# A change to a kernel

A Trainium2 kernel in raw Bass. Each change is traced through the code before it is run; then its result is given, and at the end why.

## The inputs

From the reference program:

~~~python
kernel_name = 'mk_adaln_attn_ffn_d1_seqx_r4_e64c4a'
~~~

The reference program's inputs, by name, type and shape:

~~~text
x: float32 [4, 512, 512]
fside_BxSxS_0: float32 [4, 512, 512]
cond_512: float32 [4, 128]
L0_cond_w: float32 [512]
L0_cond_u: float32 [512]
L0_attn_W_in: float32 [512, 512]
L0_attn_b_in: float32 [512]
L0_attn_W_decay: float32 [512, 512]
L0_attn_b_decay: float32 [512]
L0_attn_W_gate: float32 [512, 512]
L0_attn_b_gate: float32 [512]
L0_attn_W_out: float32 [512, 512]
L0_attn_b_out: float32 [512]
L0_attn_decay_bias: float32 [512]
L0_cond2_w: float32 [512]
L0_cond2_u: float32 [512]
L0_ffn_Wg: float32 [512, 8]
L0_ffn_w1: float32 [8, 512, 2048]
L0_ffn_w2: float32 [8, 2048, 512]
~~~

## The kernel

This version passes the check below. Parts that the changes do not touch are left out, as marked.

~~~python
from contextlib import ExitStack
import math
import concourse.bass as bass
from concourse import mybir
F32 = mybir.dt.float32
F32R = mybir.dt.float32r
BF16 = mybir.dt.bfloat16
I32 = mybir.dt.int32
U32 = mybir.dt.uint32
ALU = mybir.AluOpType
ACT = mybir.ActivationFunctionType
AX = mybir.AxisListType
P = 128
B, T, C = 4, 512, 512
CT = C // P
TT = T // P
NE, DFF, TOPK = 8, 2048, 2
CAP = math.ceil(1.25 * B * T * TOPK / NE)
ST = CAP // P
ROW = C + NE + 1
NO_TOKEN = 1 << 20
CAPV, DEN_MIN = 30.0, 1e-8
MD2_MIN = 1e-10
FT = DFF // P
FC = 4
NC = FT // FC
W1C, W2C, U1C, U2C, BIN, BGATE, BOUT, BDEC, DBIAS = range(9)
GATE_TILES = [(m, e) for m in range(3) for e in range(CT)]
IN_PSUM = 4
Z_COPIES = len(GATE_TILES) - IN_PSUM
UNITS = [(c, b, p) for c, b in ((0, 0), (0, 1), (1, 0), (0, 2), (1, 1), (0, 3), (1, 2), (1, 3)) for p in range(2)]
RATIO_BUFFER = {(0, 0): 0, (0, 1): 1, (1, 0): 0, (0, 2): 0, (1, 1): 1, (0, 3): 1, (1, 2): 0, (1, 3): 0}
def unit_no(c, b, p):
    return UNITS.index((c, b, p))
class Steps:
    def __init__(self, eng, sem, base):
        self.eng, self.sem, self.base, self.n = eng, sem, base, 0
    def mark(self, ins):
        ins.then_inc(self.sem, 1)
        self.n += 1
    def wait(self):
        self.eng.wait_ge(self.sem, self.base + self.n)
    def do(self, ins):
        self.mark(ins)
        self.wait()
def build_program(nc, x, fside, cond, w1c, u1c, W_in, b_in, W_decay, b_decay, W_gate, b_gate,
                  W_out, b_out, decay_bias, w2c, u2c, Wg, w1, w2, out):
    slots = nc.dram_tensor("slots", ((NE + 1) * CAP, ROW), F32, kind="Internal").ap()
    out_rows = out.rearrange("b t c -> (b t) c")
    with ExitStack() as ctx:
        def sb(name, shape, dt=F32):
            return ctx.enter_context(nc.sbuf_tensor(name, shape, dt))
# ... lines 53 to 55 left out
        with ExitStack() as early:
            cond_buffers = [early.enter_context(nc.sbuf_tensor(name, [P, 2, CT, T], F32)) for name in ("kT", "ek", "ekv")]
# ... lines 58 to 60 left out
        load_sems = [ctx.enter_context(nc.semaphore(name)) for name in (
            "weights_in", "rows_in", "w1_high", "w1_low", "w2_high", "w2_low",
            *(f"first_rows_in_{i}" for i in range(ST - 1)))]
        count_sem = ctx.enter_context(nc.semaphore("count_done"))
# ... lines 65 to 72 left out
        def _(sp):
            first["sync"](sp)
            second["sync"](sp)
        @block.gpsimd
        def _(pool):
            first["gpsimd"](pool)
            second["gpsimd"](pool)
        @block.tensor
        def _(pe):
            first["tensor"](pe)
            second["tensor"](pe)
        @block.scalar
        def _(act):
            first["scalar"](act)
            second["scalar"](act)
        @block.vector
        def _(dve):
            first["vector"](dve)
            second["vector"](dve)
def load_chunk(sp, sem, raw1, raw2, w1, w2, e, c):
    hidden = slice(c * FC * P, (c + 1) * FC * P)
    sp.dma_start(raw1, w1[bass.ds(e, 1), :, hidden].rearrange("o (t p) f -> p (o t) f", p=P)).then_inc(sem, 16)
    sp.dma_start(raw2, w2[bass.ds(e, 1), hidden, :].rearrange("o (t p) n -> p (o t) n", p=P)).then_inc(sem, 16)
def first_pieces(place0):
    raw1, raw2, w1h, w1l, w2h, w2l = place0
    return ([(raw1[:, 0, :, n * P:(n + 1) * P], w1h[:, n], w1l[:, n], 0) for n in range(2)] +
            [(raw2[:, 0, 0], w2h[:, 0], w2l[:, 0], 1)])
def conditioning_and_routing(nc, ctx, phase, ident, counts, s_count, rows, cond_buffers, place0, load_sems,
# ... lines 101 to 103 left out
    def sb(name, shape, dt=F32):
        return phase.enter_context(nc.sbuf_tensor(name, shape, dt))
    def ps(name, shape, dt=F32):
        return phase.enter_context(nc.psum_tensor(name, shape, dt))
    def sem(name):
        return ctx.enter_context(nc.semaphore(name))
    lower = sb("lower", [P, P], BF16)
    ones = sb("ones", [P, P], BF16)
# ... lines 112 to 150 left out
    carry = sb("carry", [P, NE], BF16)
# ... lines 152 to 169 left out
    ps_count = ps_small[:, 64:72]
# ... lines 171 to 194 left out
    s_ev_x2, s_ev_r2, s_logit = sem("x2_rows_ready"), sem("r2_rows_ready"), sem("logits_done")
    s_route, s_shift, s_pexp, s_sel, s_pos, s_dest = (
        sem("route_steps"), sem("shift_ready"), sem("prob_exp"), sem("sel_ready"), sem("pos_done"), sem("dest_ready"))
    SETUP_MD2 = 20
    N_V = 9
    N_VEC = N_V + 1
    ROUTE_STEPS = 15 + 2 * TT
    REC_STEPS = 1 + CT
    vec_cond = z_gate[:, 0, :]
    vec_rows = z_gate[0:N_V * CT, 1, 0:P]
    def col(b, c, ct):
        at = b * (2 * CT) + c * CT + ct
        return slice(at, at + 1)
    def sync_program(sp):
        def load_f(b):
            sp.dma_start(f_rows[:], fside[b].rearrange("(i p) c -> p i c", p=P)).then_inc(s_f_in, 16)
        def load_x(b):
            sp.dma_start(x_rows, x[b].rearrange("(i p) c -> p i c", p=P)).then_inc(s_x_in, 16)
        def store(b):
            sp.wait_ge(s_ev_x2, TT * (b + 1))
            sp.dma_start(out_rows[b * T:(b + 1) * T].rearrange("(i p) c -> p i c", p=P), x_rows).then_inc(s_x2_out, 16)
        def load_w(n):
            sp.dma_start(wm[:, n], (W_in, W_decay, W_gate, W_out)[n].rearrange("(t p) n -> p t n", p=P)).then_inc(s_w, 16)
        def clear_slots(first, last):
            for e in range(first, last):
                sp.dma_start(slots[e * CAP:(e + 1) * CAP, :].rearrange("(p i) c -> p i c", i=ST),
                             r2_rows[:, 0:1, :].to_broadcast([P, ST, ROW])).then_inc(s_init, 16)
# ... lines 222 to 255 left out
    def gpsimd_program(pool):
# ... lines 257 to 268 left out
        setup.mark(g.iota(token_no[:], [[P, B * TT]], base=0, channel_multiplier=1))
        g.memset(carry[:], 0.0).then_inc(s_consts, 1)
        def ek_products(b, p):
            pool.wait_ge(s_ek, 2 * b + p + 1)
            g.tensor_tensor(ekv[:, b % 2, 2 * p], ek[:, b % 2, 2 * p], kT[:, b % 2, 2 * p], ALU.mult)
            g.tensor_tensor(ekv[:, b % 2, 2 * p + 1], ek[:, b % 2, 2 * p + 1], kT[:, b % 2, 2 * p + 1],
                            ALU.mult).then_inc(s_ekv, 1)
        def products(u):
            c, b, p = UNITS[u]
            pool.wait_ge(s_euk, u + 1)
            g.tensor_tensor(eukv[:, p, 0], euk[:, p, 0], kT[:, b % 2, 2 * p], ALU.mult)
            g.tensor_tensor(eukv[:, p, 1], euk[:, p, 1], kT[:, b % 2, 2 * p + 1], ALU.mult).then_inc(s_eukv, 1)
        def own_add(u):
            r = u % 2
            pool.wait_ge(s_num, 2 * u + 2)
            pool.wait_ge(s_eukv, u + 1)
            pool.dma_start(sums[r][:, :, 0], eukv[:, r], accum_op=ALU.add).then_inc(s_own[r], 16)
        def newton(u):
            r = u % 2
            pool.wait_ge(s_rec, u + 1)
            for i in range(2):
                g.tensor_tensor(sums[r][:, i, 1], sums[r][:, i, 1], euk[:, r, i], ALU.mult)
            pool.wait_ge(s_own[r], 16 * (u // 2 + 1))
            for i in range(2):
                last = g.tensor_tensor(sums[r][:, i, 0], sums[r][:, i, 0], euk[:, r, i], ALU.mult)
            last.then_inc(s_newton, 1)
        def dispatch(b, first, last):
            pool.wait_ge(s_dest, b + 1)
            pool.wait_ge(s_init, 16 * NE)
            pool.wait_ge(s_disp, 16)
            for i in range(first, last):
                pool.wait_ge(s_ev_r2, TT * b + i + 1)
                for k in range(TOPK):
                    pool.indirect_dma_start(
                        out=slots, out_offset=bass.IndirectOffsetOnAxis(ap=dest[:, b % 2, k, i:i + 1], axis=0),
                        in_=rows_of(b)[:, i, :], in_offset=None, bounds_check=NE * CAP - 1, oob_is_err=False,
                    ).then_inc(s_disp, 16)
# ... lines 306 to 374 left out
    def tensor_program(pe):
        pe.wait_ge(s_pool_setup, 8)
        def vec_turn():
            pe.wait_ge(s_vec, 16 * N_VEC)
            nc.tensor.transpose(ps_small[:, 0:N_V * CT], vec_rows, ident[0:N_V * CT, 0:N_V * CT]).then_inc(s_vt, 1)
        def transpose_f(b, ct):
            if ct == 0:
                pe.wait_ge(s_f_in if b else s_f_half, 16 * (b + 1))
            if b == 0 and ct == CT // 2:
                pe.wait_ge(s_f_in, 16)
            if b > 0 or ct > 0:
                pe.wait_ge(s_k, CT * b + ct)
            for i in range(TT):
                last = nc.tensor.transpose(ps_f[:, i * P:(i + 1) * P], f_rows[:, i, ct * P:(ct + 1) * P], ident[:])
            last.then_inc(s_f_tp, 1)
        def transpose_x(b, ct):
            if ct == 0:
                pe.wait_ge(s_x_in, 16 * (b + 1))
                if b >= 2:
                    pe.wait_ge(s_x2, CT * (b - 2) + 2)
            if b > 0 or ct > 0:
                pe.wait_ge(s_xT, CT * b + ct)
            for i in range(TT):
                last = nc.tensor.transpose(ps_x[:, i * P:(i + 1) * P], x_rows[:, i, ct * P:(ct + 1) * P], ident[:])
            last.then_inc(s_x_tp, 1)
        def gate_begin(k):
            if k == 0:
                pe.wait_ge(s_r1_half, 1)
            m, e = GATE_TILES[k]
            for dt in range(2):
                nc.tensor.matmul(ps_mm[:, k % 3, :], wm[:, m, dt, e * P:(e + 1) * P], ratio_of(0, 0)[:, dt],
                                 start=(dt == 0), stop=False)
# ... lines 407 to 436 left out
        def x2_row(b, i):
            if i == 0:
                pe.wait_ge(s_x2, CT * (b + 1))
                if b >= 1:
                    pe.wait_ge(s_ev_r2, TT * b)
            elif b < B - 1:
                pe.wait_ge(s_ev_x2, TT * b + i)
            elif i >= 2:
                pe.wait_ge(s_ev_x2, TT * b + i - 1)
            for ct in range(CT):
                last = nc.tensor.transpose(x2_bank(b, i)[:, ct * P:(ct + 1) * P], xT[:, b % 2, ct, i * P:(i + 1) * P], ident[:])
            last.then_inc(s_to_x2, 1)
        def r2_row(b, i):
            if i == 0:
                pe.wait_ge(s_r2, b + 1)
                pe.wait_ge(s_ev_x2, TT * (b + 1))
            else:
                pe.wait_ge(s_ev_r2, TT * b + i)
            for ct in range(CT):
                last = nc.tensor.transpose(r2_bank(b, i)[:, ct * P:(ct + 1) * P], sig[:, ct, i * P:(i + 1) * P], ident[:])
            last.then_inc(s_to_r2, 1)
        def project_tile(e):
            b = B - 1
            for dt in range(CT):
                if e == 0:
                    pe.wait_ge(s_y, CT * b + dt + 1)
                    pe.wait_ge(s_gates, CT * B)
                last = nc.tensor.matmul(bank(e), wm[:, 3, dt, e * P:(e + 1) * P], z_gate[:, dt, :],
                                        start=(dt == 0), stop=(dt == CT - 1))
            last.then_inc(s_wo, 1)
        def logits_tile(ct):
            if ct == 0:
                pe.wait_ge(s_num, 2 * len(UNITS))
            pe.wait_ge(s_r2, B + ct)
            if ct == 0:
                nc.tensor.matmul(last_logit.rearrange("p i e -> p (i e)"), ident[:], zeros[:], start=True, stop=False)
            for i in range(TT):
                last = nc.tensor.matmul(last_logit[:, i, :], sig[:, ct, i * P:(i + 1) * P], wg[:, ct, :],
                                        start=False, stop=(ct == CT - 1 and i == TT - 1))
            if ct == CT - 1:
                last.then_inc(s_logit, 1)
        def r2_tile(ct):
            if ct == 0:
                pe.wait_ge(s_x2, CT * (B - 1) + 2)
                pe.wait_ge(s_ev_x2, TT * (B - 1))
                pe.wait_ge(s_ev_r2, TT * (B - 1))
                pe.wait_ge(s_k, CT * B)
            pe.wait_ge(s_r2, B + ct)
            for i in range(TT):
                last = nc.tensor.transpose(r2_bank(B - 1, i)[:, ct * P:(ct + 1) * P], sig[:, ct, i * P:(i + 1) * P], ident[:])
                if ct == CT - 1:
                    last.then_inc(s_to_r2, 1)
        def logits(b):
            pe.wait_ge(s_r2, b + 1)
            if b >= 1:
                pe.wait_ge(s_dest, b)
            for i in range(TT):
                for ct in range(CT):
                    last = nc.tensor.matmul(ps_logit[:, i, :], sig[:, ct, i * P:(i + 1) * P], wg[:, ct, :],
                                            start=(ct == 0), stop=(ct == CT - 1))
            last.then_inc(s_logit, 1)
        def places(b):
            pe.wait_ge(s_sel, b + 1)
            for i in range(TT):
                nc.tensor.matmul(ps_pos[:, i, :], lower[:], sel[:, i, :], start=True, stop=False)
                for j in range(i):
                    nc.tensor.matmul(ps_pos[:, i, :], ones[:], sel[:, j, :], start=False, stop=False)
                last = nc.tensor.matmul(ps_pos[:, i, :], ones[:], carry[:], start=False, stop=True)
            last.then_inc(s_pos, 1)
        transpose_f(0, 0)
# ... lines 507 to 619 left out
        logits(2)
        r2_row(2, 1)
        project_tile(0)
        project_tile(1)
        places(2)
        r2_row(2, 2)
        project_tile(2)
        r2_row(2, 3)
        project_tile(3)
        logits_tile(0)
        logits_tile(1)
        logits_tile(2)
        logits_tile(3)
        r2_tile(0)
        r2_tile(1)
        places(3)
        r2_tile(2)
        r2_tile(3)
        x2_row(3, 0)
        x2_row(3, 1)
        x2_row(3, 2)
        x2_row(3, 3)
        pe.wait_ge(s_dest, B)
        nc.tensor.matmul(ps_count, ones[:], carry[:], start=True, stop=True).then_inc(s_count, 1)
    def scalar_program(act):
        a = nc.scalar
        def f_tile(b, ct):
            act.wait_ge(s_f_tp, CT * b + ct + 1)
            if b >= 2 and ct % 2 == 0:
                act.wait_ge(s_bwd, 2 * (unit_no(1, b - 2, ct // 2) + 1))
                act.wait_ge(s_eukv, unit_no(1, b - 2, ct // 2) + 1)
            a.activation(ek[:, b % 2, ct], ps_f[:], ACT.Relu, scale=-1.0, bias=cap_k[:])
            a.activation(kT[:, b % 2, ct], ps_f[:], ACT.Copy).then_inc(s_k, 1)
        def ek_exp(b, p):
            act.wait_ge(s_k, CT * b + 2 * p + 2)
            pair = ek[:, b % 2, 2 * p:2 * p + 2]
            a.activation(pair, pair, ACT.Exp, scale=-1.0, bias=cap_k[:]).then_inc(s_ek, 1)
        def own(u):
            c, b, p = UNITS[u]
            act.wait_ge(s_k, CT * b + 2 * p + 2)
            if u >= 2:
                act.wait_ge(s_newton, u - 1)
            for i in range(2):
                ct = 2 * p + i
                a.activation(euk[:, p, i], kT[:, b % 2, ct], ACT.Relu, scale=-1.0,
                             bias=cap_u[:, c, ct:ct + 1]).then_inc(s_capped, 1)
            for i in range(2):
                act.wait_ge(s_capped, 2 * u + i + 1)
                last = a.activation(euk[:, p, i], euk[:, p, i], ACT.Exp, scale=-1.0, bias=own_bias[:, col(b, c, 2 * p + i)])
            last.then_inc(s_euk, 1)
        def first_sums(u):
            c, b, p = UNITS[u]
            for i in range(2):
                act.wait_ge(s_bwd, 2 * u + i + 1)
                a.activation(sums[p][:, i, :, 0], sums[p][:, i, :, 0], ACT.Copy,
                             scale=inv_md2[:, col(b, c, 2 * p + i)]).then_inc(s_first, 1)
        def first_reciprocal(u):
            r = u % 2
            act.wait_ge(s_den, u + 1)
            act.wait_ge(s_eukv, u + 1)
            a.activation(euk[:, r], sums[r][:, :, 1], ACT.Ln).then_inc(s_ln, 1)
            act.wait_ge(s_ln, u + 1)
            a.activation(euk[:, r], euk[:, r], ACT.Exp, scale=-1.0).then_inc(s_rec, 1)
        def copy_x(b, ct):
            act.wait_ge(s_x_tp, CT * b + ct + 1)
            if b >= 2 and ct == 0:
                act.wait_ge(s_sig2, b - 1)
            a.activation(xT[:, b % 2, ct], ps_x[:], ACT.Copy).then_inc(s_xT, 1)
        def gate_source(k):
            m, e = GATE_TILES[k]
            return (z_in, z_dec, z_gate)[m], (vec[:, BIN, e:e + 1], bdec[:, e:e + 1], vec[:, BGATE, e:e + 1])[m], e
        def gate_sum(b, k):
            if k == 0 and b >= 1:
                act.wait_ge(s_wo, CT * b)
            z, bias, e = gate_source(k)
            act.wait_ge(s_mm, 12 * b + k + 1)
            a.activation(z[:, e], ps_mm[:, k % 3, :], ACT.Identity, bias=bias).then_inc(s_z, 1)
        def gate_inputs(b):
            act.wait_ge(s_z, Z_COPIES * b + CT)
            a.activation(z_in[:], z_in[:], ACT.Silu)
            act.wait_ge(s_z, Z_COPIES * (b + 1))
            a.activation(z_dec[:], z_dec[:], ACT.Sigmoid).then_inc(s_dec, 1)
        def gate_sigmoid(b, k):
            z, bias, e = gate_source(k)
            act.wait_ge(s_mm, 12 * b + k + 1)
            a.activation(z[:, e], ps_mm[:, k % 3, :], ACT.Sigmoid, bias=bias).then_inc(s_gates, 1)
        def sigmoid_x(b):
            act.wait_ge(s_xT, CT * (b + 1))
            if b >= 1:
                act.wait_ge(s_r1, b)
            if b >= 2:
                act.wait_ge(s_to_r2, TT * (b - 1))
                act.wait_ge(s_logit, b - 1)
            a.activation(sig[:], xT[:, b % 2], ACT.Sigmoid).then_inc(s_sig1, 1)
        def sigmoid_x2(b):
            act.wait_ge(s_x2, CT * (b + 1))
            act.wait_ge(s_r1, b + 2)
            a.activation(sig[:], xT[:, b % 2], ACT.Sigmoid).then_inc(s_sig2, 1)
        def sigmoid_tile(ct):
            act.wait_ge(s_x2, CT * (B - 1) + ct + 1)
            if ct == 0:
                act.wait_ge(s_r1, B)
                act.wait_ge(s_to_r2, TT * (B - 1))
                act.wait_ge(s_logit, B - 1)
            a.activation(sig[:, ct], xT[:, (B - 1) % 2, ct], ACT.Sigmoid).then_inc(s_sig2, 1)
        def exponentials():
            act.preload_act_table_set("natural_log_exp_and_others")
        def x2_row(b, i):
            if i == 0:
                act.wait_ge(s_x_tp, CT * min(b + 2, B))
                act.wait_ge(s_x2_out, 16 * b)
            act.wait_ge(s_to_x2, TT * b + i + 1)
            a.activation(x_rows[:, i], x2_bank(b, i), ACT.Copy).then_inc(s_ev_x2, 1)
        def r2_row(b, i):
            if i == 0:
                act.wait_ge(s_init, 16 * NE)
                act.wait_ge(s_disp, 16 * (1 + TT * TOPK * min(b, B - 2)))
            act.wait_ge(s_to_r2, TT * b + i + 1)
            a.activation(rows_of(b)[:, i, 0:C], r2_bank(b, i), ACT.Copy).then_inc(s_ev_r2, 1)
        def probabilities(b):
            act.wait_ge(s_shift, b + 1)
            a.activation(pe_[:], pe_[:], ACT.Exp).then_inc(s_pexp, 1)
        setup = Steps(act, s_setup_a, 0)
        def ew_exp():
            act.wait_ge(s_setup_v, 3)
            setup.do(a.activation(ew[:], vec[:, W1C:W2C + 1, :], ACT.Exp))
            setup.do(a.activation(ew[:], ew[:], ACT.Exp, scale=-1.0))
        def tf_exp():
            act.wait_ge(s_setup_v, 6)
            setup.do(a.activation(tf[:], tf[:], ACT.Exp, scale=-1.0))
        def ownb():
            act.wait_ge(s_setup_v, SETUP_MD2)
            setup.do(a.activation(own_bias[:, 0:B * 2 * CT], one_md2[:], ACT.Ln))
            a.activation(own_bias[:], own_bias[:], ACT.Identity, scale=-1.0, bias=cap_k[:]).then_inc(s_consts, 1)
        act.preload_act_table_set("natural_log_exp_and_others")
        act.dma_start(vec_cond[:], cond.rearrange("b d -> (b d)").partition_broadcast(P)).then_inc(s_vec, 16)
# ... lines 756 to 954 left out
        for raw, high, _, which in first_pieces(place0):
            a.activation(high, raw, ACT.Copy).then_inc(load_sems[2 + 2 * which], 1)
        probabilities(3)
        r2_row(3, 0)
# ... lines 959 to 965 left out
    def vector_program(dve):
# ... lines 967 to 1000 left out
        def backward(u):
            c, b, p = UNITS[u]
            if c == 0:
                dve.wait_ge(s_ekv, 2 * b + p + 1)
            if u >= 2:
                dve.wait_ge(s_ratio, u - 1)
            for i in range(2):
                ct = 2 * p + i
                v.tensor_tensor_scan(sums[p][:, i, 1, ::-1], d0(b, c, ct, T), ek[:, b % 2, ct, ::-1], 0.0, ALU.mult, ALU.add)
                v.tensor_tensor_scan(sums[p][:, i, 0, ::-1], d0(b, c, ct, T), ekv[:, b % 2, ct, ::-1], 0.0,
                                     ALU.mult, ALU.add).then_inc(s_bwd, 1)
        def fold(u):
            c, b, p = UNITS[u]
            for i in range(2):
                dve.wait_ge(s_first, 2 * u + i + 1)
                for n in (1, 0):
                    s = sums[p][:, i, n]
                    v.tensor_tensor_scan(s[:, 1:T], d0(b, c, 2 * p + i, T - 1), s[:, 1:T], s[:, 0:1], ALU.mult,
                                         ALU.add).then_inc((s_num, s_scan)[n], 1)
        def complete(u):
            c, b, p = UNITS[u]
            dve.wait_ge(s_scan, 2 * u + 2)
            dve.wait_ge(s_euk, u + 1)
            v.tensor_tensor(sums[p][:, :, 1], sums[p][:, :, 1], euk[:, p], ALU.add).then_inc(s_added, 1)
            dve.wait_ge(s_added, u + 1)
            for i in range(2):
                last = v.tensor_scalar(sums[p][:, i, 1], sums[p][:, i, 1], den_min[:, col(b, c, 2 * p + i)], None, ALU.max)
            last.then_inc(s_den, 1)
        def ratio(u):
            c, b, p = UNITS[u]
            dve.wait_ge(s_newton, u + 1)
            if p == 0 and c == 0 and b >= 2:
                dve.wait_ge(s_r2, b - 1)
            if p == 0 and c == 1 and b < B - 1:
                dve.wait_ge(s_mm, 12 * (b + 1))
            if p == 0 and c == 1 and b == B - 1:
                dve.wait_ge(s_r2, b)
            v.scalar_tensor_tensor(out=ratio_of(c, b)[:, 2 * p:2 * p + 2], in0=sums[p][:, :, 1], scalar=2.0, in1=sums[p][:, :, 0],
                                   op0=ALU.subtract, op1=ALU.mult).then_inc(s_ratio, 1)
        def first_half():
            dve.wait_ge(s_sig1, 1)
            dve.wait_ge(s_ratio, unit_no(0, 0, 0) + 1)
            v.scalar_tensor_tensor(out=ratio_of(0, 0)[:, 0:2], in0=ratio_of(0, 0)[:, 0:2], scalar=neg_scale[:, 0:1],
                                   in1=sig[:, 0:2], op0=ALU.mult, op1=ALU.mult).then_inc(s_r1_half, 1)
        def first_out(b):
            dve.wait_ge(s_sig1, b + 1)
            dve.wait_ge(s_ratio, unit_no(0, b, 1) + 1)
            part = slice(2 if b == 0 else 0, CT)
            v.scalar_tensor_tensor(out=ratio_of(0, b)[:, part], in0=ratio_of(0, b)[:, part], scalar=neg_scale[:, b:b + 1],
                                   in1=sig[:, part], op0=ALU.mult, op1=ALU.mult).then_inc(s_r1, 1)
        def decay_inputs(b):
            dve.wait_ge(s_dec, b + 1)
            v.scalar_tensor_tensor(out=z_in[:], in0=z_dec[:], scalar=1.0, in1=z_in[:],
                                   op0=ALU.subtract, op1=ALU.mult).then_inc(s_rec_steps, 1)
        def states(b):
            dve.wait_ge(s_rec_steps, REC_STEPS * b + 1)
            for e in range(CT):
                v.tensor_tensor_scan(z_in[:, e], z_dec[:, e], z_in[:, e], 0.0, ALU.mult, ALU.subtract).then_inc(s_rec_steps, 1)
        def products_y(b):
            for e in range(CT):
                dve.wait_ge(s_rec_steps, REC_STEPS * b + 2 + e)
                dve.wait_ge(s_gates, CT * b + e + 1)
                v.tensor_tensor(z_gate[:, e], z_gate[:, e], z_in[:, e], ALU.mult).then_inc(s_y, 1)
        def residual(b):
            for e in range(CT):
                dve.wait_ge(s_wo, CT * b + e + 1)
                v.scalar_tensor_tensor(out=xT[:, b % 2, e], in0=bank(e), scalar=vec[:, BOUT, e:e + 1],
                                       in1=xT[:, b % 2, e], op0=ALU.add, op1=ALU.add).then_inc(s_x2, 1)
        def second_out(b):
            dve.wait_ge(s_sig2, b + 1)
            dve.wait_ge(s_ratio, unit_no(1, b, 1) + 1)
            v.scalar_tensor_tensor(out=sig[:], in0=ratio_of(1, b), scalar=neg_scale[:, b:b + 1], in1=sig[:],
                                   op0=ALU.mult, op1=ALU.mult).then_inc(s_r2, 1)
        def residual_tile(e):
            b = B - 1
            dve.wait_ge(s_wo, CT * b + e + 1)
            v.scalar_tensor_tensor(out=xT[:, b % 2, e], in0=bank(e), scalar=vec[:, BOUT, e:e + 1],
                                   in1=xT[:, b % 2, e], op0=ALU.add, op1=ALU.add).then_inc(s_x2, 1)
        def second_out_tile(ct):
            b = B - 1
            dve.wait_ge(s_sig2, B + ct)
            dve.wait_ge(s_ratio, unit_no(1, b, ct // 2) + 1)
            v.scalar_tensor_tensor(out=sig[:, ct], in0=ratio_of(1, b)[:, ct], scalar=neg_scale[:, b:b + 1], in1=sig[:, ct],
                                   op0=ALU.mult, op1=ALU.mult).then_inc(s_r2, 1)
# ... lines 1085 to 1103 left out
        def place(b, st):
# ... lines 1105 to 1117 left out
            for k in range(TOPK):
                st.mark(v.tensor_tensor(slot_t[:, k], slot_f[:], oh[:, k], ALU.mult))
            st.mark(v.tensor_tensor(carry[:], carry[:], sel_sum[:], ALU.add))
            st.wait()
            st.do(v.tensor_reduce(dest_f[:], slot_t[:], AX.X, ALU.add))
            v.tensor_tensor(dest[:, b % 2], dest_f[:], top_f[:], ALU.add).then_inc(s_dest, 1)
            assert st.n == ROUTE_STEPS, st.n
        dve.wait_ge(s_pool_setup, 8)
# ... lines 1126 to 1223 left out
        residual_tile(2)
        second_out_tile(0)
        second_out_tile(1)
        residual_tile(3)
        second_out_tile(2)
        second_out_tile(3)
        select(3, routing[3])
        def first_low(n):
            raw, high, low, which = first_pieces(place0)[n]
            dve.wait_ge(load_sems[2 + 2 * which], n + 1 if which == 0 else 1)
            v.tensor_tensor(low, raw, high.bitcast(F32), ALU.subtract).then_inc(load_sems[3 + 2 * which], 1)
        first_low(0)
        place(3, routing[3])
        dve.wait_ge(s_count, 1)
        v.tensor_scalar(counts[:], ps_count, 1.0, float(CAP), ALU.max, ALU.min).then_inc(s_count, 1)
        dve.wait_ge(s_count, 2)
        first_low(1)
        first_low(2)
    return {"sync": sync_program, "gpsimd": gpsimd_program, "tensor": tensor_program,
            "scalar": scalar_program, "vector": vector_program}
def experts(nc, ctx, ident, counts, rows, s_count, place0, load_sems, slots, out_rows, w1, w2):
    def sb(name, shape, dt=F32):
        return ctx.enter_context(nc.sbuf_tensor(name, shape, dt))
    def ps(name, shape, dt=F32):
        return ctx.enter_context(nc.psum_tensor(name, shape, dt))
    def sem(name):
        return ctx.enter_context(nc.semaphore(name))
    raw1, raw2, w1h, w1l, w2h, w2l = place0
    xh, xl = sb("xh", [P, CT, CAP], F32R), sb("xl", [P, CT, CAP], F32R)
    next_xh, next_xl = sb("next_xh", [P, CT, CAP], F32R), sb("next_xl", [P, CT, CAP], F32R)
    hh, hl = sb("hh", [P, 2, CAP], F32R), sb("hl", [P, 2, CAP], F32R)
    y = sb("y", [P, ST, C])
    gate, next_gate = sb("gate", [P, ST]), sb("next_gate", [P, ST])
    token, next_token = sb("token", [P, ST], U32), sb("next_token", [P, ST], U32)
    ps_h = ps("ps_h", [P, 2, 512])
    ps_t = ps("ps_t", [P, CT, P])
    ps_y = ps("ps_y", [P, ST, C])
    s_w, s_rows, s_wh1, s_wl1, s_wh2, s_wl2 = load_sems[:6]
    s_first_rows = load_sems[6:]
    s_next, s_next_gate, s_next_token = sem("next_rows_in"), sem("next_gate_ready"), sem("next_token_ready")
    s_tp, s_xh, s_xl = sem("rows_transposed2"), sem("x_high"), sem("x_low")
    s_h, s_hh, s_hl, s_f = sem("hidden_done"), sem("hidden_high"), sem("hidden_low"), sem("hidden_used")
    s_cur_h, s_cur_l = sem("x_high_current"), sem("x_low_current")
    s_ya, s_yv = sem("y_even"), sem("y_odd")
    s_gate, s_token, s_add = sem("gate_ready"), sem("token_ready"), sem("rows_added")
    s_y0, s_h0 = sem("y_cleared"), sem("hidden_cleared")
    s_out = {i: sem(f"output_tile_{i}_done") for i in (2, 3, 4, 0)}
    WIDE = 512
    HALF = CAP // 2
    WIDTHS = range(2 * P, CAP + 1, P // 4)
    TURN_FROM = 2
    EVEN_ORDER, ODD_ORDER = (2, 4, 0), (3, 1)
    Y_EVEN, Y_ODD = len(EVEN_ORDER), len(ODD_ORDER)
    def weights(sp, e, c, parity):
        load_chunk(sp, s_w, raw1[:, parity], raw2[:, parity], w1, w2, e, c)
    def first_turned(i):
        return ps_y[:, i, :].rearrange("p (t q) -> p t q", q=P)
    def hidden_part(wide, j, k):
        return (k, k * HALF, (k + 1) * HALF) if wide else (j, 0, WIDE)
    def sync_program(sp):
        def chunk(e, c):
            sp.wait_ge(s_wl2, 16 * e + (4 * c + 4))
            sp.nop(nofuse=True)
            sp.wait_ge(s_w, 128 * e + 32 * (c + 2))
            sp.nop(nofuse=True)
            weights(sp, e + (c + 2) // NC, (c + 2) % NC, c % 2)
        def next_rows(e):
            sp.wait_ge(s_tp, ST * (e + 1))
            sp.nop(nofuse=True)
            sp.wait_ge(s_next_gate, e + 1)
            sp.nop(nofuse=True)
            sp.wait_ge(s_next_token, e + 1)
            sp.nop(nofuse=True)
            sp.dma_start(rows[:], slots[bass.ds(e * CAP + CAP, CAP)].rearrange("(i p) c -> p i c", p=P)).then_inc(s_next, 16)
        def expert(e, last):
            if not last:
                next_rows(e)
            for c in range(NC - 2 if last else NC):
                chunk(e, c)
# ... lines 1303 to 1305 left out
        with sp.Fori(1, NE - 1) as e:
            expert(e, False)
        expert(NE - 1, True)
        sp.wait_ge(s_w, 32 * NE * NC)
        sp.sem_inc(s_w, 32)
        sp.wait_ge(s_next, 16 * (NE - 1))
    def gpsimd_program(pool):
        g = nc.gpsimd
        for s in s_first_rows:
            pool.wait_ge(s, 16)
        pool.wait_ge(s_rows, 16)
        g.tensor_copy(next_token[:], rows[:, :, C + NE:ROW].bitcast(U32).rearrange("p i o -> p (i o)")).then_inc(s_next_token, 1)
        pool.wait_ge(s_wl1, 2)
        pool.wait_ge(s_wl2, 1)
        g.memset(y[:], 0.0).then_inc(s_y0, 1)
        def expert(e, first, last=False):
            pool.wait_ge(s_next_token, e + 1)
            if not first:
                pool.wait_ge(s_add, 16 * ST * e)
            pool.nop(nofuse=True)
            g.tensor_copy(token[:], next_token[:]).then_inc(s_token, 1)
            pool.wait_ge(s_token, e + 1)
            if not last:
                pool.wait_ge(s_next, 16 * (e + 1))
                pool.nop(nofuse=True)
                g.tensor_copy(next_token[:], rows[:, :, C + NE:ROW].bitcast(U32).rearrange("p i o -> p (i o)")).then_inc(s_next_token, 1)
            pool.wait_ge(s_y0, 1)
            for i in (*range(2, ST), 0, 1):
                if i % 2 == 0:
                    pool.wait_ge(s_ya, Y_EVEN * (e + 1) + EVEN_ORDER.index(i) + 1)
                else:
                    pool.wait_ge(s_yv, Y_ODD * (e + 1) + ODD_ORDER.index(i) + 1)
                pool.nop(nofuse=True)
                pool.indirect_dma_start(
                    out=out_rows, out_offset=bass.IndirectOffsetOnAxis(ap=token[:, i:i + 1], axis=0),
                    in_=y[:, i, :], in_offset=None, bounds_check=B * T - 1, oob_is_err=False,
                    compute_op=ALU.add).then_inc(s_add, 16)
        expert(0, True)
        with pool.Fori(1, NE - 1) as e:
            expert(e, False)
        expert(NE - 1, False, True)
        pool.wait_ge(s_add, 16 * ST * NE)
    def tensor_program(pe):
        def first_turn(i):
            pe.wait_ge(s_first_rows[i] if i < ST - 1 else s_rows, 16)
            for ct in range(CT):
                last = nc.tensor.transpose(first_turned(i)[:, ct, :], rows[:, i, ct * P:(ct + 1) * P], ident[:])
            last.then_inc(s_tp, 1)
        def turn(e, i):
            pe.wait_ge(s_next, 16 * (e + 1))
            pe.wait_ge(s_xl, ST * (e + 1) + i)
            for ct in range(CT):
                last = nc.tensor.transpose(ps_t[:, ct, :], rows[:, i, ct * P:(ct + 1) * P], ident[:])
            last.then_inc(s_tp, 1)
        def turn_one_of(e, q, first, last):
            if last == first + 1:
                if first < ST:
                    turn(e, first)
                else:
                    pe.nop(nofuse=True)
                return
            middle = (first + last) // 2
            with pe.If(q < TURN_FROM + middle):
                turn_one_of(e, q, first, middle)
            with pe.Else():
                turn_one_of(e, q, middle, last)
        def up(hidden, j, count):
            def products(n):
                wide = n > WIDE
                for k in range(2 if wide else 1):
                    if wide:
                        pe.wait_ge(s_hl, 2 * hidden + (k + 1))
                    else:
                        pe.wait_ge(s_hl, 2 * hidden)
                    bank, lo, hi = hidden_part(wide, j, k)
                    hi = min(hi, n)
                    o = ps_h[:, bank, 0:hi - lo]
                    for dt in range(CT):
                        nc.tensor.matmul(o, w1h[:, j, dt, :], xh[:, dt, lo:hi], start=(dt == 0), stop=False)
                        nc.tensor.matmul(o, w1h[:, j, dt, :], xl[:, dt, lo:hi], start=False, stop=False)
                        last = nc.tensor.matmul(o, w1l[:, j, dt, :], xh[:, dt, lo:hi], start=False, stop=(dt == CT - 1))
                    last.then_inc(s_h, 1 if wide else 2)
            def choose(widths):
                if len(widths) == 1:
                    products(widths[0])
                    return
                middle = (len(widths) - 1) // 2
                with pe.If(count < widths[middle] + 1):
                    choose(widths[:middle + 1])
                with pe.Else():
                    choose(widths[middle + 1:])
            pe.wait_ge(s_wl1, hidden + 1)
            choose(WIDTHS)
        def down(hidden, j, count, first=False, last=False):
            def slot_tile(i):
                tok = slice(i * P, (i + 1) * P)
                nc.tensor.matmul(ps_y[:, i, :], hh[:, j, tok], w2h[:, j], start=first, stop=False)
                nc.tensor.matmul(ps_y[:, i, :], hl[:, j, tok], w2h[:, j], start=False, stop=False)
                return nc.tensor.matmul(ps_y[:, i, :], hh[:, j, tok], w2l[:, j], start=False, stop=last)
            pe.wait_ge(s_wl2, hidden + 1)
            pe.wait_ge(s_hl, 2 * hidden + 4)
            for i in range(2, ST):
                with pe.If(count > i * P):
                    done = slot_tile(i)
                    if last:
                        done.then_inc(s_out[i], 1)
                if last:
                    with pe.Else():
                        pe.sem_inc(s_out[i], 1)
            done = slot_tile(0)
            if last:
                done.then_inc(s_out[0], 1)
            slot_tile(1).then_inc(s_f, 1)
        pe.sem_inc(s_f, 2)
        pe.wait_ge(s_count, 2)
        pe.wait_ge(s_wl1, 2)
        pe.wait_ge(s_wl2, 1)
        for n in range(30):
            nc.tensor.matmul(ps_t[:].rearrange("p t q -> p (t q)"), w1h[:, 0, n % CT], w2h[:, 0], start=True, stop=True)
        for i in range(ST):
            first_turn(i)
        with pe.Fori(0, NE) as e:
            count = pe.value_load(counts[0:1, bass.ds(e, 1)], min_val=1, max_val=CAP)
            pe.wait_ge(s_cur_h, e + 1)
            pe.wait_ge(s_cur_l, e + 1)
            pe.wait_ge(s_hl, 2 * FT * e + 2)
            pe.nop(nofuse=True)
            with pe.Fori(0, FT // 2) as q:
                at = e * FT + q * 2
                up(at, 0, count)
                with pe.If(q > 0):
                    down(at - 1, 1, count)
                up(at + 1, 1, count)
                with pe.If(q < 1):
                    pe.wait_ge(s_ya, Y_EVEN * (e + 1))
                    pe.wait_ge(s_yv, Y_ODD * (e + 1))
                    down(at, 0, count, first=True)
                with pe.Else():
                    down(at, 0, count)
                with pe.If(q < TURN_FROM):
                    pe.nop(nofuse=True)
                with pe.Else():
                    with pe.If(e < NE - 1):
                        turn_one_of(e, q, 0, ST + 1)
            down(e * FT + (FT - 1), 1, count, last=True)
    def by_width(eng, e, body):
        count = eng.value_load(counts[0:1, bass.ds(e, 1)], min_val=1, max_val=CAP)
        with eng.If(count < WIDE + 1):
            body(False)
        with eng.Else():
            body(True)
    def tile_no(i):
        return nc.s_assert_within(i, 0, ST - 1, skip_runtime_bounds_check_because=(
            "the branch around it is taken from the first tile's turn on"))
    def turned_before(j):
        return {0: (-(1 + TURN_FROM // 2) - 1, 2), 2: (-TURN_FROM, 1)}.get(j)
    def scalar_program(act):
        a = nc.scalar
        def token_high(e, i):
            act.wait_ge(s_tp, ST * (e + 1) + i + 1)
            a.activation(next_xh[:, :, bass.ds(i * P, P)], ps_t[:], ACT.Copy).then_inc(s_xh, 1)
        def split(e, c, j):
            hidden = e * FT + c * FC + j
            if j == 2:
                act.wait_ge(s_w, 128 * e + 32 * c + 64)
            a.activation(w1h[:, j % 2], raw1[:, bass.ds((c + j // 2) % 2, 1), :, (j + 2) % FC * P:((j + 2) % FC + 1) * P]
                         .rearrange("p o t q -> p (o t) q"), ACT.Copy).then_inc(s_wh1, 1)
            act.wait_ge(s_f, hidden + 2)
            a.activation(w2h[:, (j + 1) % 2], raw2[:, bass.ds((c + (j + 1) // FC) % 2, 1), (j + 1) % FC]
                         .rearrange("p o n -> p (o n)"), ACT.Copy).then_inc(s_wh2, 1)
        act.sem_inc(s_ya, Y_EVEN)
        act.wait_ge(s_count, 2)
        for i in range(ST):
            act.wait_ge(s_tp, i + 1)
            a.activation(xh[:, :, i * P:(i + 1) * P], first_turned(i), ACT.Copy).then_inc(s_xh, 1)
        act.sem_inc(s_cur_h, 1)
        with act.Fori(0, NE) as e:
            def body(wide):
                with act.Fori(0, NC) as c:
                    for j in range(FC):
                        hidden = e * FT + c * FC + j
                        if turned_before(j):
                            more, start = turned_before(j)
                            with act.If(c > start - 1):
                                with act.If(e < NE - 1):
                                    token_high(e, tile_no(c * 2 + more))
                        act.wait_ge(s_f, hidden + 1)
                        for k in range(2 if wide else 1):
                            bank, lo, hi = hidden_part(wide, j % 2, k)
                            act.wait_ge(s_h, 2 * hidden + (k + 1 if wide else 2))
                            a.activation(hh[:, j % 2, lo:hi], ps_h[:, bank, 0:hi - lo], ACT.Relu).then_inc(s_hh, 1 if wide else 2)
                        if j == FC - 1:
                            with act.If(c > NC - 2):
                                with act.If(e < NE - 1):
                                    act.wait_ge(s_xh, ST * (e + 2))
                                    a.activation(xh[:], next_xh[:], ACT.Copy).then_inc(s_cur_h, 1)
                                    split(e, c, j)
                            with act.Else():
                                split(e, c, j)
                        else:
                            split(e, c, j)
                act.wait_ge(s_gate, e + 1)
                act.wait_ge(s_y0, 1)
                act.wait_ge(s_token, e + 1)
                for i in EVEN_ORDER if wide else (2, 0):
                    act.wait_ge(s_out[i], e + 1)
                    a.activation(y[:, i], ps_y[:, i, :], ACT.Copy, scale=gate[:, i:i + 1]).then_inc(
                        s_ya, 2 if i == 2 and not wide else 1)
            by_width(act, e, body)
    def vector_program(dve):
        v = nc.vector
        def token_low(e, i):
            dve.wait_ge(s_xh, ST * (e + 1) + i + 1)
            v.tensor_tensor(next_xl[:, :, bass.ds(i * P, P)], ps_t[:],
                            next_xh[:, :, bass.ds(i * P, P)].bitcast(F32), ALU.subtract).then_inc(s_xl, 1)
        def split(e, c, j):
            hidden = e * FT + c * FC + j
            dve.wait_ge(s_wh1, hidden + 3)
            v.tensor_tensor(w1l[:, j % 2], raw1[:, bass.ds((c + j // 2) % 2, 1), :, (j + 2) % FC * P:((j + 2) % FC + 1) * P]
                            .rearrange("p o t q -> p (o t) q"), w1h[:, j % 2].bitcast(F32), ALU.subtract).then_inc(s_wl1, 1)
            dve.wait_ge(s_wh2, hidden + 2)
            v.tensor_tensor(w2l[:, (j + 1) % 2], raw2[:, bass.ds((c + (j + 1) // FC) % 2, 1), (j + 1) % FC]
                            .rearrange("p o n -> p (o n)"), w2h[:, (j + 1) % 2].bitcast(F32), ALU.subtract).then_inc(s_wl2, 1)
        dve.sem_inc(s_hl, 2)
        dve.sem_inc(s_yv, Y_ODD)
        v.memset(ps_h[:], 0.0).then_inc(s_h0, 1)
        for i in range(ST):
# ... lines 1533 to 1536 left out
        dve.wait_ge(s_xl, ST)
        dve.sem_inc(s_cur_l, 1)
        for s in s_first_rows:
            dve.wait_ge(s, 16)
        dve.wait_ge(s_rows, 16)
        v.tensor_copy(next_gate[:], rows[:, :, C:C + 1].rearrange("p i o -> p (i o)")).then_inc(s_next_gate, 1)
        with dve.Fori(0, NE) as e:
            dve.wait_ge(s_next_gate, e + 1)
            dve.wait_ge(s_ya, Y_EVEN * (e + 1))
            dve.wait_ge(s_yv, Y_ODD * (e + 1))
            v.tensor_copy(gate[:], next_gate[:]).then_inc(s_gate, 1)
            dve.wait_ge(s_gate, e + 1)
            def body(wide):
                with dve.Fori(0, NC) as c:
                    for j in range(FC):
                        hidden = e * FT + c * FC + j
                        if turned_before(j):
                            more, start = turned_before(j)
                            with dve.If(c > start - 1):
                                with dve.If(e < NE - 1):
                                    token_low(e, tile_no(c * 2 + more))
                        for k in range(2 if wide else 1):
                            bank, lo, hi = hidden_part(wide, j % 2, k)
                            dve.wait_ge(s_hh, 2 * hidden + (k + 1 if wide else 2))
                            v.scalar_tensor_tensor(out=hl[:, j % 2, lo:hi], in0=ps_h[:, bank, 0:hi - lo], scalar=0.0,
                                                   in1=hh[:, j % 2, lo:hi].bitcast(F32), op0=ALU.max,
                                                   op1=ALU.subtract).then_inc(s_hl, 1 if wide else 2)
                        if j == FC - 1:
                            with dve.If(c > NC - 2):
                                with dve.If(e < NE - 1):
                                    dve.wait_ge(s_xl, ST * (e + 2))
                                    v.tensor_copy(xl[:], next_xl[:]).then_inc(s_cur_l, 1)
                                    dve.wait_ge(s_next, 16 * (e + 1))
                                    dve.wait_ge(s_gate, e + 1)
                                    v.tensor_copy(next_gate[:], rows[:, :, bass.ds(e + (C + 1), 1)].rearrange("p i o -> p (i o)")).then_inc(s_next_gate, 1)
                                    split(e, c, j)
                            with dve.Else():
                                split(e, c, j)
                        else:
                            split(e, c, j)
                dve.wait_ge(s_y0, 1)
                dve.wait_ge(s_token, e + 1)
                for i in ODD_ORDER:
                    if i == 1:
                        dve.wait_ge(s_f, e * FT + (FT + 2))
                    else:
                        dve.wait_ge(s_out[i], e + 1)
                    v.tensor_scalar(y[:, i], ps_y[:, i, :], gate[:, i:i + 1], None, ALU.mult).then_inc(s_yv, 1)
            by_width(dve, e, body)
    return {"sync": sync_program, "gpsimd": gpsimd_program, "tensor": tensor_program,
            "scalar": scalar_program, "vector": vector_program}
_INS = ["x", "fside_BxSxS_0", "cond_512", "L0_cond_w", "L0_cond_u", "L0_attn_W_in", "L0_attn_b_in",
        "L0_attn_W_decay", "L0_attn_b_decay", "L0_attn_W_gate", "L0_attn_b_gate", "L0_attn_W_out",
        "L0_attn_b_out", "L0_attn_decay_bias", "L0_cond2_w", "L0_cond2_u", "L0_ffn_Wg", "L0_ffn_w1", "L0_ffn_w2"]
def kernel(**inputs):
# ... lines 1592 to 1597 left out
    for name in _INS:
        a = _np.ascontiguousarray(inputs[name])
        arrays[f"in_{name}_dram"] = a
        args.append(nc.dram_tensor(f"in_{name}_dram", a.shape, _mybir.dt.from_np(a.dtype), kind="ExternalInput").ap())
    args.append(nc.dram_tensor("out_0_dram", (B, T, C), _mybir.dt.float32, kind="ExternalOutput").ap())
# ... lines 1603 to 1606 left out
~~~

## The check

Each version is built for the chip and then run in the instruction-level simulator with its race detector on. The run must end, and the outputs must be finite and agree with the reference within bounds. A version can fail by a data race, a semaphore race, a deadlock, NaN or inf, wrong values, a read of memory that it has not written, or a refusal by the build. The simulator fills memory that was never written with NaN and refuses most reads of bytes that still belong to an earlier tile.

## Change 1, to the kernel above

~~~diff
--- before.py
+++ after.py
@@ -635,12 +635,13 @@
         places(3)
         r2_tile(2)
         r2_tile(3)
+        pe.wait_ge(s_dest, B)
+        nc.tensor.matmul(ps_count, ones[:], carry[:], start=True, stop=True).then_inc(s_count, 1)
         x2_row(3, 0)
         x2_row(3, 1)
         x2_row(3, 2)
         x2_row(3, 3)
-        pe.wait_ge(s_dest, B)
-        nc.tensor.matmul(ps_count, ones[:], carry[:], start=True, stop=True).then_inc(s_count, 1)
+        pe.wait_ge(s_ev_r2, TT * B)
     def scalar_program(act):
         a = nc.scalar
         def f_tile(b, ct):
@@ -1239,6 +1240,7 @@
         dve.wait_ge(s_count, 2)
         first_low(1)
         first_low(2)
+        dve.wait_ge(s_ev_r2, TT * B)
     return {"sync": sync_program, "gpsimd": gpsimd_program, "tensor": tensor_program,
             "scalar": scalar_program, "vector": vector_program}
 def experts(nc, ctx, ident, counts, rows, s_count, place0, load_sems, slots, out_rows, w1, w2):
@@ -1267,12 +1269,12 @@
     s_ya, s_yv = sem("y_even"), sem("y_odd")
     s_gate, s_token, s_add = sem("gate_ready"), sem("token_ready"), sem("rows_added")
     s_y0, s_h0 = sem("y_cleared"), sem("hidden_cleared")
-    s_out = {i: sem(f"output_tile_{i}_done") for i in (2, 3, 4, 0)}
+    s_out = {i: sem(f"output_tile_{i}_done") for i in (4, 3, 2, 0)}
     WIDE = 512
     HALF = CAP // 2
     WIDTHS = range(2 * P, CAP + 1, P // 4)
     TURN_FROM = 2
-    EVEN_ORDER, ODD_ORDER = (2, 4, 0), (3, 1)
+    EVEN_ORDER, ODD_ORDER = (4, 2, 0), (3, 1)
     Y_EVEN, Y_ODD = len(EVEN_ORDER), len(ODD_ORDER)
     def weights(sp, e, c, parity):
         load_chunk(sp, s_w, raw1[:, parity], raw2[:, parity], w1, w2, e, c)
@@ -1330,7 +1332,7 @@
                 pool.nop(nofuse=True)
                 g.tensor_copy(next_token[:], rows[:, :, C + NE:ROW].bitcast(U32).rearrange("p i o -> p (i o)")).then_inc(s_next_token, 1)
             pool.wait_ge(s_y0, 1)
-            for i in (*range(2, ST), 0, 1):
+            for i in (*range(ST - 1, 1, -1), 0, 1):
                 if i % 2 == 0:
                     pool.wait_ge(s_ya, Y_EVEN * (e + 1) + EVEN_ORDER.index(i) + 1)
                 else:
@@ -1404,12 +1406,12 @@
                 return nc.tensor.matmul(ps_y[:, i, :], hh[:, j, tok], w2l[:, j], start=False, stop=last)
             pe.wait_ge(s_wl2, hidden + 1)
             pe.wait_ge(s_hl, 2 * hidden + 4)
-            for i in range(2, ST):
+            for i in range(ST - 1, 1, -1):
                 with pe.If(count > i * P):
                     done = slot_tile(i)
                     if last:
                         done.then_inc(s_out[i], 1)
-                if last:
+                if first:
                     with pe.Else():
                         pe.sem_inc(s_out[i], 1)
             done = slot_tile(0)
@@ -1420,7 +1422,7 @@
         pe.wait_ge(s_count, 2)
         pe.wait_ge(s_wl1, 2)
         pe.wait_ge(s_wl2, 1)
-        for n in range(30):
+        for n in range(38):
             nc.tensor.matmul(ps_t[:].rearrange("p t q -> p (t q)"), w1h[:, 0, n % CT], w2h[:, 0], start=True, stop=True)
         for i in range(ST):
             first_turn(i)
@@ -1481,6 +1483,8 @@
         act.sem_inc(s_cur_h, 1)
         with act.Fori(0, NE) as e:
             def body(wide):
+                if not wide:
+                    act.sem_inc(s_ya, 1)
                 with act.Fori(0, NC) as c:
                     for j in range(FC):
                         hidden = e * FT + c * FC + j
@@ -1507,10 +1511,9 @@
                 act.wait_ge(s_gate, e + 1)
                 act.wait_ge(s_y0, 1)
                 act.wait_ge(s_token, e + 1)
-                for i in EVEN_ORDER if wide else (2, 0):
+                for i in EVEN_ORDER if wide else EVEN_ORDER[1:]:
                     act.wait_ge(s_out[i], e + 1)
-                    a.activation(y[:, i], ps_y[:, i, :], ACT.Copy, scale=gate[:, i:i + 1]).then_inc(
-                        s_ya, 2 if i == 2 and not wide else 1)
+                    a.activation(y[:, i], ps_y[:, i, :], ACT.Copy, scale=gate[:, i:i + 1]).then_inc(s_ya, 1)
             by_width(act, e, body)
     def vector_program(dve):
         v = nc.vector
~~~

### Trace

1. The diff, hunk by hunk.
- PE, first phase: `pe.wait_ge(s_dest, B)` and the `ps_count` matmul (bf16 `ones`, `carry`, increments `s_count`) move ahead of the four `x2_row(3, i)`. A wait `s_ev_r2 >= TT * B` = 16 closes the program.
- DVE, first phase: the same wait on `s_ev_r2` after `first_low(2)`.
- Experts: the `s_out` dictionary is reordered; `EVEN_ORDER` goes from (2, 4, 0) to (4, 2, 0).
- Pool: scatter order goes from 2, 3, 4, 0, 1 to 4, 3, 2, 0, 1.
- PE `down`: tiles run 4, 3, 2; the `Else` with `pe.sem_inc(s_out[i], 1)` moves from `last` to `first`.
- PE warm-up: 30 matmuls become 38 into `ps_t`.
- ACT: a narrow body starts with `act.sem_inc(s_ya, 1)`; its final loop is `EVEN_ORDER[1:]` = (2, 0), with one increment each instead of 2 then 1.

2. Count matmul. Does `carry` hold its final value? `place(3)` marks the `carry` add and waits with `st.wait()` before the reduce and the `dest` write that increments `s_dest`. So `s_dest >= 4` orders the read. `places(3)` read the old `carry` earlier. DVE then reads `ps_count` after `s_count >= 1`, and its own increment gives 2. Those values are unchanged.

3. Could the earlier count hang? `s_dest` reaches 4 through `place(3)`, which needs `places(3)`, earlier on PE. It does not need `x2_row(3, ...)` by any printed line. The last `s_ev_r2` values come from ACT `r2_row(3, i)`, which needs `s_to_r2` from `r2_tile(3)`, ahead of the new PE wait. ACT lines 959 to 965 are left out, so the order of `x2_row(3, i)` and `r2_row(3, i)` there is not visible. Each needs only PE transposes that PE can issue.

4. Phase boundary. Formerly `s_count >= 2` implied that PE had passed the x2 transposes. Now DVE can get there earlier and go on to `v.memset(ps_h[:], 0.0)`. The new wait for 16 holds it until every r2 row is evacuated. Whether x2 banks share space with `ps_h`, and whether x2 evacuation precedes r2 on ACT, lies in omitted lines; no finding is drawn from this.

5. `down` with the moved `Else`. For each expert and each i in 4, 3, 2, either `count > i * P` is true and the last `down` increments `s_out[i]` on the matmul, or it is false and the first `down` does it by `sem_inc`. `count` is constant within an expert, so there is exactly one increment per expert. Middle trips have neither flag and no `Else`.

6. Can the early `s_out` increment meet a wait of the previous expert? For expert e at q = 0, PE waits `s_ya >= 3(e+1)` and `s_yv >= 2(e+1)` before `down(at, 0, count, first=True)`. If those counts mean what they meant before, the consumers of expert e-1 have already passed their `s_out` waits. For tile 3, `s_yv` alone shows that DVE evacuated it. For tiles 2 and 4 it rests on `s_ya`, which is traced in step 9.

7. Skipped tiles. With count = 300, tiles 3 and 4 have no matmul. DVE still evacuates tile 3 after its wait; it reads older finite contents of `ps_y[:, 3, :]`, since the first turns filled all five. PE is not writing that bank for this expert. On the narrow path `count <= 512`, so tile 4 is skipped by PE exactly when ACT skips it.

8. Pool order against counts. In expert e, tile 4 waits `s_ya >= 3(e+1)+1`, tile 3 `s_yv >= 2(e+1)+1`, tile 2 `s_ya >= 3(e+1)+2`, tile 0 `s_ya >= 3(e+1)+3`, and tile 1 `s_yv >= 2(e+1)+2`. A narrow body gives the first from `sem_inc`, and tiles 2 and 0 give the other two. The total is 3, so no shortage and no hang. `y[:, 4]` is then cleared zeros or older finite data, and `s_y0` guards the clear. If the slots of tile 4 are unused, `bounds_check=B * T - 1` drops their token numbers.

9. Is the new `act.sem_inc(s_ya, 1)` ordered after the previous expert's increments? Take e = 1 narrow after expert 0. `s_ya` begins at 3. Expert 0 raises it to 4 and 5, and its last activation is `a.activation(y[:, 0], ps_y[:, 0, :], ...)`, whose completion should give 6. ACT's next printed actions are the loop edge, `eng.value_load(counts...)`, `eng.If(count < WIDE + 1)` and `act.sem_inc(s_ya, 1)`. None of them waits on `s_ya` or on anything the activation produces. The Trainium skill (PSUM) states that sequencer-only semaphore operations wait only for earlier engine instructions to be dispatched, so such an increment may fire while the engine instruction is in flight.

10. Who can be misled by that? With `s_ya` = 5 and the tile-0 activation in flight, the early increment makes it 6.
- PE at expert 1, q = 0 waits `s_ya >= 6` ahead of `down(..., first=True)`, which overwrites `ps_y[:, 0, :]`.
- DVE at the top of expert 1 waits `s_ya >= 6`, then rewrites `gate`, which that activation reads as `scale=gate[:, 0:1]`.
- Pool in expert 0 waits `s_ya >= 3 + 2 + 1` = 6 for tile 0, then reads `y[:, 0, :]`, possibly before ACT has written it.
In each case the threshold can be met either by the activation's increment or by the sequencer's.

11. Does another wait close it? PE also waits `s_yv` and `s_hl`; DVE's tile 1 waits only on `s_f`, so tile 0's ACT evacuation does not appear in `s_yv`, but `down` waits `s_hl >= 36`, which DVE reaches only after ACT's Relu of hidden 16, behind that evacuation, so PE's overwrite of `ps_y` is ordered. PE's expert 1 waits `s_cur_h >= 2`, which ACT increments inside expert 0, before the final loop. ACT's `s_f` and `s_h` waits in expert 1 come after the `sem_inc`. Pool has only the `s_ya` count for tile 0. The old code attached the doubled increment to the tile-2 activation, so engine FIFO order protected it; that protection is removed. For e = 0 the problem is absent, because only the initial `sem_inc` of 3 precedes.

12. Is a narrow expert after another expert likely? B*T*TOPK / NE = 4096 / 8 = 512 tokens on average, with the branch at 512. Some of experts 1 to 7 should be narrow, so the path should run.

13. Remaining changes. The 38 warm-up matmuls write the same `ps_t` with `start=True, stop=True` and index `w1h[:, 0, n % CT]` with 4 values, so the extra eight add no operand. The dictionary reorder keeps the same four names.

14. Weighing. Counts balance, values look unaffected, and no cycle appears. The fault found is the unordered standalone increment of `s_ya`: waits for 3(e+1) can be met by a different increment, with data races on `gate` and `y` behind it. The semaphore fault is met first, before those accesses. What remains open is whether the value load and branches delay ACT, or whether the checker treats a `sem_inc` as ordered behind an activation on its engine. The forecast is a semaphore race, with moderate confidence.

Verdict before the run: it fails with a semaphore race (chance of passing: 36 in 100).

### Result

The version failed with a semaphore race.

~~~text
SemaphoreRace: Activation (I-3250) increments semaphore 182:y_even from 12 to 13 and is not ordered after Pool (I-688)'s wait for it >= 10, which can be met by Activation (I-3697) (incremented it to 10) and also by this update: on hardware the wait may pass after either.
~~~

## Trying a fix

Steps 9 to 11 found it. The 12 to 13 update, I-3250, is narrow expert 3's `act.sem_inc(s_ya, 1)`; Pool's wait for 10 belongs to expert 2, where I-3697 is likely the wide tile-4 activation. The standalone increment must wait for the earlier activations' counts.

~~~diff
--- before.py
+++ after.py
@@ -1485,4 +1485,5 @@
             def body(wide):
                 if not wide:
+                    act.wait_ge(s_ya, Y_EVEN * (e + 1))
                     act.sem_inc(s_ya, 1)
                 with act.Fori(0, NC) as c:
~~~

For expert 3 the new wait asks for 12, so the increment to 13 follows every increment that Pool, PE or DVE counted up to 12. Expert 0 asks for the initial 3. ACT waits only for its own earlier work, so no cycle arises and each expert still adds three. The early `s_out` increments appear ordered by PE's waits. A hidden later fault remains possible, but the count arithmetic favours a pass. Chance of passing: 87 in 100.

The patched version passed the check.

The pass confirms that the wait on `s_ya` supplies the missing order; the patched version was not run on a chip. It cures the fault, because the standalone increment now follows the earlier activations' completions. In a narrow body, ACT now waits first for its last evacuation of the expert before. "must wait for the earlier activations' counts" is too strict: for the reported pair, order after Pool's wait would also do, and for the waits of PE and DVE order after those waits.

## Why change 1 failed

An increment that a wait did not count is safe when it is ordered after that wait, or after the increments that the wait counted. The early `act.sem_inc(s_ya, 1)` had neither order.

Before the change both held. The first `s_ya` increment of an expert belonged to an activation, which queues behind ACT's earlier ones. It also followed `act.wait_ge(s_token, e + 1)`, and Pool writes that token only after `pool.wait_ge(s_add, 16 * ST * e)`, hence after all scatters of the expert before.

The patch restores the order after the counted increments alone, and the pass shows that this is enough; no order after Pool's wait is needed.

In the reported order, the value before the update already satisfies Pool's wait. The chip is exposed all the same: the Trainium skill (PSUM) says sequencer semaphore operations wait only for dispatch. In the failing version the increment can stand in for that of an unfinished tile-0 activation and let Pool scatter `y[:, 0]` early; that was not run.

The trace in hindsight. Step 9 decided it: the standalone increment has no order against the expert before. Steps 10 and 11 worked out the waits for 6 around expert 0's unfinished tile-0 activation; the message names Pool's wait for 10, in expert 2, against a later update. It is the same instruction and another pair.

Step 11's "so engine FIFO order protected it" holds, since FIFO puts an activation's increment after those of ACT's earlier activations. It leaves out a second protection, `act.wait_ge(s_token, e + 1)`, which gave order after Pool's waits. Step 3 is false in "Each needs only PE transposes": the printed `r2_row` also waits on `s_init` and `s_disp`, and `x2_row` on `s_x2_out`.

The two runs answer step 14's doubt: the checker does not take a bare `sem_inc` as ordered behind earlier activations on its engine, and in the patched version a wait for their increments was enough. Steps 3 and 4 stayed open on left-out lines. The failing run names only the semaphore race, so the races on `gate` and `y` that step 10 expected behind the increment were not shown by a run.

To carry over. When an increment moves earlier in a loop whose semaphore only counts upward, check, for each wait that does not count it, that it still follows either that wait or the increments that the wait counted. A bare `sem_inc` does not wait for earlier activations to finish, so its place behind them in the program does not give that order; a wait for their counts, or anything that orders it after the consumers' waits, does.
